# A change to a kernel

A Trainium2 kernel in Tile for eight cores. Each change is traced through the code before it is run; then its result is given, and at the end why.

## The inputs

From the reference program:

~~~python
kernel_name = 'mk_adaln_d1_jaxref_r4_1663d6'
~~~

The reference program's inputs, by name, type and shape, before any split over the cores:

~~~text
L0_attn_hidden_states: bfloat16 [2, 2048, 512]
L0_attn_in_proj_w: bfloat16 [2048, 512]
L0_attn_conv_w: bfloat16 [1024, 1, 4]
L0_attn_conv_b: bfloat16 [1024]
L0_attn_x_proj_w: bfloat16 [160, 1024]
L0_attn_dt_proj_w: bfloat16 [1024, 128]
L0_attn_dt_proj_b: bfloat16 [1024]
L0_attn_A_log: bfloat16 [1024, 16]
L0_attn_D: bfloat16 [1024]
L0_attn_out_proj_w: bfloat16 [512, 1024]
L0_ffn_factors: bfloat16 [8, 512, 512]
L0_ffn_bias: bfloat16 [512]
L0_c: bfloat16 [2, 512]
L0_wmod: bfloat16 [512, 3072]
~~~

## The kernel

This version passes the check below.

~~~python
from contextlib import ExitStack
import numpy as np
import concourse.bass as bass
from concourse import mybir
BF = mybir.dt.bfloat16
F32 = mybir.dt.float32
AF = mybir.ActivationFunctionType
ALU = mybir.AluOpType
GROUPS = [list(range(8))]
W8 = ("core_a", "core_b", "hbm")
P = 128
NST = 16
EPS = 1e-5
NCH = 4
TC = 512
H = 256
NG = NCH * NST
WARM = 5
def input_shard_spec():
    return {
        "L0_attn_hidden_states": ("core_a", None, None),
        "L0_attn_x_proj_w": (None, W8),
        "L0_attn_dt_proj_w": (W8, None),
        "L0_attn_dt_proj_b": (W8,),
        "L0_attn_A_log": (W8, None),
        "L0_attn_D": (W8,),
        "L0_attn_out_proj_w": (None, W8),
        "L0_ffn_factors": (None, W8, None),
        "L0_wmod": (None, W8),
    }
def kernel(tc, ins, outs):
    nc = tc.nc
    x = ins["L0_attn_hidden_states"]
    out = outs[0]
    table_np = np.zeros((8, 4), np.float32)
    for r in range(8):
        table_np[r, r // 4] = 1.0
        table_np[r, 2] = 0.0 if r % 4 == 0 else 1.0
    table_dram = nc.inline_tensor(table_np, name="core_table")
    with ExitStack() as es:
        const = es.enter_context(tc.sbuf_pool(name="const", bufs=1))
        work = es.enter_context(tc.sbuf_pool(name="work", bufs=2))
        small = es.enter_context(tc.sbuf_pool(name="small", bufs=4))
        bcp = es.enter_context(tc.sbuf_pool(name="bcp", bufs=2))
        scp = es.enter_context(tc.sbuf_pool(name="scp", bufs=3))
        psm = es.enter_context(tc.psum_pool(name="psm", bufs=3))
        psb = es.enter_context(tc.psum_pool(name="psb", bufs=2))
        psy = es.enter_context(tc.psum_pool(name="psy", bufs=1))
        es.enter_context(tc.manual_schedule())
        open_colls = []
        ncoll = [0]
        def exchange(dst, src, **word):
            while open_colls:
                yield
            open_colls.append(1)
            ncoll[0] += 1
            with tc.collective(replica_groups=GROUPS, shared_outs=[dst], sems=1, stream=f"x{ncoll[0] % 4}") as cc:
                yield
                (recv,) = cc.sems
                inc = cc.remote_dma_broadcast_einops(dst, src, remote_sem=recv, **word)
                cc.wait_inc(recv, inc, acquire=[dst])
            open_colls.pop()
            yield
        def gather(dst, src, pat="R p f -> S p R f"):
            return exchange(dst, src, repeat=pat)
        def a2a(dst, src, pat="R p S f -> S p R f"):
            return exchange(dst, src, rearrange=pat)
        def run(g):
            for _ in g:
                pass
        zero1 = const.tile([P, 1], F32, name="zero1")
        nc.vector.memset(zero1[:], 0.0)
        warm = const.tile([P, 1], F32, name="warm")
        nc.scalar.activation(warm[:], zero1[:], AF.Silu)
        ones = const.tile([P, P], F32, name="ones")
        nc.gpsimd.memset(ones[:], 1.0)
        ident = const.tile([P, P], BF, name="ident")
        nc.gpsimd.affine_select(out=ident[:], in_=ones[:], pattern=[[1, P]], base=0, channel_multiplier=-1,
                                compare_op=ALU.is_equal, fill=0.0)
        cmod = const.tile([8, P], BF, name="cmod")
        nc.scalar.dma_start(out=cmod[:], in_=ins["L0_c"][:, :].rearrange("b (k p) -> (b k) p", p=P))
        wmod = bcp.tile([P, 4, 384], BF, name="wmod", tag="Ct")
        nc.sync.dma_start(out=wmod[:], in_=ins["L0_wmod"][:, :].rearrange("(k p) n -> p k n", p=P))
        convb = const.tile([8, P], BF, name="convb")
        nc.scalar.dma_start(out=convb[:], in_=ins["L0_attn_conv_b"][:].rearrange("(k p) -> k p", p=P))
        convw = const.tile([P, 8, 4], BF, name="convw")
        nc.scalar.dma_start(out=convw[:], in_=ins["L0_attn_conv_w"][:, :, :].rearrange("(k p) o t -> p k (o t)", p=P))
        winh = [bcp.tile([P, 4, 512], BF, name=f"winh{i}", tag="Bt") for i in range(2)]
        w_in = ins["L0_attn_in_proj_w"]
        def load_wh(i):
            nc.sync.dma_start(out=winh[i // 2][:, 2 * (i % 2):2 * (i % 2) + 2, :],
                              in_=w_in[i * 256:(i + 1) * 256, :].rearrange("(e p) h -> p e h", p=P))
        load_wh(0)
        pid = nc.sync.partition_id()
        q = pid % 4
        win = bcp.tile([P, 512], BF, name="win", tag="Ct")
        xr = [const.tile([P, 512], BF, name=f"xr{c}") for c in range(NCH)]
        def load_x(c):
            nc.sync.dma_start(out=xr[c][:], in_=x[0, bass.ds(q * P + c * TC, P), :])
        xh = const.tile([P, 512], BF, name="xh")
        nc.vector.memset(xh[:], 0.0)
        x4 = x[0].rearrange("(c t) h -> c t h", c=NCH)
        t0 = (q * P + 509) % 512
        nc.sync.dma_start(out=xh[0:3, :], in_=x4[0, bass.ds(t0, 3), :])
        nc.sync.dma_start(out=xh[3:12, :], in_=x4[bass.ds((q + 3) // 4, 3), bass.ds(t0, 3), :])
        load_x(0)
        tab = const.tile([P, 4], F32, name="tab")
        nc.sync.dma_start(out=tab[:], in_=table_dram[bass.ds(pid, 1), :].rearrange("a b -> (a b)").partition_broadcast(P))
        for i in range(1, 4):
            load_wh(i)
        wxp0 = const.tile([P, P], BF, name="wxp0")
        nc.sync.dma_start(out=wxp0[:], in_=ins["L0_attn_x_proj_w"][0:P, :])
        wxp1 = const.tile([32, P], BF, name="wxp1")
        nc.sync.dma_start(out=wxp1[:], in_=ins["L0_attn_x_proj_w"][P:160, :])
        nc.sync.dma_start(out=win[:], in_=w_in[bass.ds(pid * P + 1024, P), :])
        load_x(1)
        dtw = const.tile([P, P], BF, name="dtw")
        nc.sync.dma_start(out=dtw[:], in_=ins["L0_attn_dt_proj_w"][:, :])
        dtb = const.tile([1, P], BF, name="dtb")
        nc.sync.dma_start(out=dtb[:], in_=ins["L0_attn_dt_proj_b"][:].rearrange("(o p) -> o p", o=1))
        alog = const.tile([P, NST], BF, name="alog")
        nc.sync.dma_start(out=alog[:], in_=ins["L0_attn_A_log"][:, :])
        dvec = const.tile([P, 1], BF, name="dvec")
        nc.sync.dma_start(out=dvec[:], in_=ins["L0_attn_D"][:].rearrange("(p o) -> p o", o=1))
        load_x(2)
        load_x(3)
        wout = const.tile([P, 4, P], BF, name="wout")
        nc.sync.dma_start(out=wout[:], in_=ins["L0_attn_out_proj_w"][:, :].rearrange("(k p) e -> p k e", p=P))
        biasr = const.tile([1, 512], BF, name="biasr")
        nc.sync.dma_start(out=biasr[:], in_=ins["L0_ffn_bias"][:].rearrange("(o e) -> o e", o=1))
        epst = const.tile([P, 1], F32, name="epst")
        nc.gpsimd.memset(epst[:], EPS)
        nhalf = const.tile([P, 1], F32, name="nhalf")
        nc.gpsimd.memset(nhalf[:], -0.5)
        onesb = const.tile([16, P], BF, name="onesb")
        S = [const.tile([P, 4, 2, H + 2], BF, name=f"S{g}") for g in range(2)]
        for g in range(2):
            nc.gpsimd.memset(S[g][:, :, :, 0:1], 0.0)
        carry = const.tile([P, NST, 2, 1], BF, name="carry")
        nc.gpsimd.memset(carry[:], 0.0)
        nc.gpsimd.memset(onesb[:], 1.0)
        onesr = const.tile([1, TC], BF, name="onesr")
        nc.gpsimd.memset(onesr[:], 1.0)
        def ln_stats(src, rows, on_pool):
            st = small.tile([P, 6], F32, name="st")
            nc.vector.bn_stats(st[:rows], src)
            mvt = small.tile([P, 2], F32, name="mvt")
            nc.vector.bn_aggr(mvt[:rows], st[:rows])
            rs = small.tile([P, 1], F32, name="rs")
            if on_pool:
                ve = small.tile([P, 1], F32, name="ve")
                nc.gpsimd.tensor_tensor(out=ve[:rows], in0=mvt[:rows, 1:2], in1=epst[:rows], op=ALU.add)
                nc.gpsimd.tensor_tensor(out=rs[:rows], in0=ve[:rows], in1=nhalf[:rows], op=ALU.pow)
            else:
                lv = small.tile([P, 1], F32, name="ve")
                nc.scalar.activation(lv[:rows], mvt[:rows, 1:2], AF.Ln, bias=epst[:rows])
                nc.scalar.activation(rs[:rows], lv[:rows], AF.Exp, scale=-0.5)
            return mvt, rs
        def normalize(src, rows, dst, st):
            nc.vector.tensor_scalar(out=dst, in0=src, scalar1=st[0][:rows, 0:1], scalar2=st[1][:rows],
                                    op0=ALU.subtract, op1=ALU.mult)
        WT = [work.tile([P, 8, 512], BF, name=f"WT{a}", tag=f"WT{a}", bufs=1) for a in range(2)]
        wt_my = work.tile([P, 512], BF, name="wt_my", tag="xn0", bufs=1)
        mods = const.tile([P, 6], F32, name="mods")
        modall = const.tile([P, 8, 6], F32, name="modall")
        gmod = gather(modall[:], mods[:])
        next(gmod)
        def transpose_w(src, pool_, tag):
            tp = pool_.tile([P, 512], BF, name="tpw", tag=tag)
            for k in range(4):
                nc.tensor.transpose(tp[:, k * P:(k + 1) * P], src[:, k * P:(k + 1) * P], ident[:])
            return tp
        def make_wt(e):
            tp = transpose_w(winh[e // 4][:, e % 4, :], psy, "yp")
            if e % 2:
                nc.scalar.activation(WT[0][:, e, :], tp[:], AF.Copy)
            else:
                nc.vector.tensor_copy(WT[0][:, e, :], tp[:])
        ctp = psm.tile([P, 8], BF, name="ctp", tag="mm")
        nc.tensor.transpose(ctp[:], cmod[:], ident[0:8, 0:8])
        csil = const.tile([P, 8], BF, name="csil")
        nc.scalar.activation(csil[:], ctp[:], AF.Silu)
        cbp = psm.tile([P, 8], BF, name="cbp", tag="mm")
        nc.tensor.transpose(cbp[:], convb[:], ident[0:8, 0:8])
        cbt = const.tile([P, 8], F32, name="cbt")
        nc.vector.tensor_copy(cbt[:], cbp[:])
        modp = psm.tile([P, 3, 2], F32, name="modp", tag="mm")
        for j in range(3):
            for k in range(4):
                nc.tensor.matmul(modp[:, j, :], lhsT=wmod[:, k, j * P:(j + 1) * P],
                                 rhs=csil[:, k::4], start=(k == 0), stop=(k == 3))
        nc.vector.tensor_copy(mods[:], modp[:].rearrange("p j b -> p (j b)"))
        run(gmod)
        make_wt(0)
        make_wt(1)
        xn0 = work.tile([P, 512], BF, name="xn0", bufs=1, tag="xn1")
        mv0 = const.tile([P, 2, 2], F32, name="mv0")
        for i, src in enumerate((xh, xr[0])):
            st = small.tile([P, 6], F32, name="st")
            nc.vector.bn_stats(st[:], src[:])
            if i == 1:
                make_wt(2)
            nc.vector.bn_aggr(mv0[:, i, :], st[:])
        ve0 = const.tile([P, 2], F32, name="ve0")
        nc.gpsimd.tensor_tensor(out=ve0[:], in0=mv0[:, :, 1], in1=epst[:].to_broadcast([P, 2]), op=ALU.add)
        rs0 = const.tile([P, 2], F32, name="rs0")
        nc.gpsimd.tensor_tensor(out=rs0[:], in0=ve0[:], in1=nhalf[:].to_broadcast([P, 2]), op=ALU.pow)
        make_wt(3)
        convwf = const.tile([P, 32], F32, name="convwf")
        nc.vector.tensor_copy(convwf[:], convw[:].rearrange("p k t -> p (k t)"))
        cdiag = work.tile([P, 32, P], BF, name="cdiag", tag="OR", bufs=1)
        def conv_diag(i):
            if i % 4 < 2:
                nc.vector.tensor_scalar(out=cdiag[:, i, :], in0=ident[:], scalar1=convwf[:, i:i + 1], scalar2=None, op0=ALU.mult)
            elif i % 4 == 2:
                nc.scalar.activation(cdiag[:, i, :], ident[:], AF.Copy, scale=convwf[:, i:i + 1])
            else:
                nc.gpsimd.tensor_tensor(out=cdiag[:, i, :], in0=ident[:], in1=convwf[:, i:i + 1].to_broadcast([P, P]), op=ALU.mult)
        for i in range(4):
            conv_diag(i)
        make_wt(4)
        normalize(xr[0][:], P, xn0[:], (mv0[:, 1, :], rs0[:, 1:2]))
        normalize(xh[:], P, xh[:], (mv0[:, 0, :], rs0[:, 0:1]))
        tx = psm.tile([P, 4, P], BF, name="tx", tag="mm")
        for k in range(4):
            nc.tensor.transpose(tx[:, k, :], xn0[:, k * P:(k + 1) * P], ident[:])
        th = psm.tile([P, 4, 12], BF, name="th", tag="po", bufs=1)
        for k in range(4):
            nc.tensor.transpose(th[:, k, :], xh[0:12, k * P:(k + 1) * P], ident[0:12, 0:12])
        XPT = const.tile([P, 8, 160], BF, name="XPT")
        xp_my = const.tile([P, 160], BF, name="xp_my")
        mv3 = modall[:].rearrange("p r (j b) -> p (r j) b", b=2)
        mtmp = const.tile([P, 24], F32, name="mtmp")
        nc.vector.tensor_scalar(out=mtmp[:], in0=mv3[:, :, 0], scalar1=tab[:, 0:1], scalar2=None, op0=ALU.mult)
        m = const.tile([P, 24], F32, name="m")
        nc.vector.scalar_tensor_tensor(out=m[:], in0=mv3[:, :, 1], scalar=tab[:, 1:2], in1=mtmp[:], op0=ALU.mult, op1=ALU.add)
        ca1 = const.tile([P, 4], F32, name="ca1")
        nc.vector.tensor_scalar(out=ca1[:], in0=m[:, 4:8], scalar1=1.0, scalar2=None, op0=ALU.add)
        sa, sb = m[:, 0:4], m[:, 12:16]
        w = P + 3
        hTs = {(0,): const.tile([P, 4, 1, w], BF, name="hT0"),
               (1,): const.tile([P, 4, 1, w], BF, name="hT1"),
               (2,): const.tile([P, 4, 1, w], BF, name="hT2"),
               (3,): const.tile([P, 4, 1, w], BF, name="hT3")}
        thv = th[:].rearrange("p k (c f) -> p k c f", f=3)
        def modulate(eng_scalar, dst, src, k):
            if eng_scalar:
                nc.scalar.activation(dst, src, AF.Identity, scale=ca1[:, k:k + 1], bias=sa[:, k:k + 1])
            else:
                nc.vector.tensor_scalar(out=dst, in0=src, scalar1=ca1[:, k:k + 1], scalar2=sa[:, k:k + 1], op0=ALU.mult, op1=ALU.add)
        h0 = hTs[(0,)]
        for k in range(4):
            modulate(k % 2, h0[:, k, 0, 3:w], tx[:, k, :], k)
            modulate(not k % 2, h0[:, k, :, 0:3], thv[:, k, 0:1, :], k)
        nc.vector.tensor_scalar(out=h0[:, :, 0, 0:3], in0=h0[:, :, 0, 0:3], scalar1=tab[:, 2:3], scalar2=None, op0=ALU.mult)
        pwarm = psy.tile([P, TC], F32, name="pwarm", tag="yp")
        for _ in range(WARM):
            nc.tensor.matmul(pwarm[:], lhsT=ident[:], rhs=xr[0][:], start=True, stop=True)
        UA, GA, DL, BC = [None] * NCH, [None] * NCH, [None] * NCH, [None] * NCH
        def deint(ap):
            return ap.rearrange("p t (j two) -> p t two j", two=2)
        def par_out(ap):
            return ap.rearrange("p t (two j) -> p t two j", two=2)
        def inproj(chs, e, ):
            nt = len(chs)
            pp = psm.tile([P, nt, w], F32, name="ph", tag="mm")
            for k in range(4):
                nc.tensor.matmul(pp[:], lhsT=WT[0][:, e, k * P:(k + 1) * P], rhs=hTs[chs][:, k, :, :], start=(k == 0), stop=(k == 3))
            return pp
        def evac_h(chs, e, pp, dve):
            hp = work.tile([P, len(chs), w], BF, name=f"hp{len(chs)}", bufs=3)
            if dve:
                nc.vector.tensor_copy(hp[:], pp[:])
            else:
                nc.scalar.activation(hp[:], pp[:], AF.Copy)
            return hp
        def conv(chs, e, hp, pool_, tag):
            pc = pool_.tile([P, len(chs), P], F32, name="pc", tag=tag)
            for t in range(4):
                nc.tensor.matmul(pc[:], lhsT=cdiag[:, e * 4 + t, :], rhs=hp[:, :, t:t + P], start=(t == 0), stop=(t == 3))
            return pc
        def evac_u(u, e, pc, silu):
            nc.scalar.activation(par_out(u[:, e]), deint(pc[:]), AF.Silu if silu else AF.Identity, bias=cbt[:, e:e + 1])
        def send_tile(nt, name):
            return work.tile([P, 8, nt, P], BF, name=name, tag=f"ugs{nt}", bufs=3 - nt)
        def recv_tile(nt, name):
            return const.tile([P, 8, nt, P], BF, name=name)
        step = [-1]
        def short(shape, dt_, name):
            po_free = 0 <= step[0] < 38
            return psm.tile(shape, dt_, name=name, tag="po" if po_free else "mm", bufs=1 if po_free else 3)
        def fl(t):
            return t[:].rearrange("p r t f -> p r (t f)")
        def xproj(chs, u):
            nt = len(chs)
            dl = work.tile([P, nt * P], BF, name="dl", bufs=1)
            bc = work.tile([32, nt * P], BF, name="bc", bufs=1)
            pd = psm.tile([P, nt, P], F32, name="pd", tag="mm")
            for e in range(8):
                nc.tensor.matmul(pd[:], lhsT=XPT[:, e, 0:P], rhs=u[:, e], start=(e == 0), stop=(e == 7))
            pb = psm.tile([32, nt, P], F32, name="pb", tag="mm")
            for e in range(8):
                nc.tensor.matmul(pb[:], lhsT=XPT[:, e, P:160], rhs=u[:, e], start=(e == 0), stop=(e == 7))
            yield
            nc.scalar.activation(dl[:], pd[:].rearrange("p t f -> p (t f)"), AF.Copy)
            nc.scalar.activation(bc[:], pb[:].rearrange("p t f -> p (t f)"), AF.Copy)
            yield dl, bc
        def send_dl_bc(chs, dl, bc):
            nt = len(chs)
            DLt = recv_tile(nt, f"DL{chs[0]}")
            yield from gather(fl(DLt), dl[:])
            BCd = nc.dram_tensor(f"BC{chs[0]}", [32, nt * 2, 8, 64], BF)
            yield from gather(BCd[:, :, :, :], bc[:].rearrange("p (t j) -> p t j", j=64), "R p t j -> S p t R j")
            for t, c in enumerate(chs):
                DL[c] = DLt[:, :, t, :]
                BC[c] = BCd[:, 2 * t:2 * t + 2, :, :].rearrange("n t r j -> n t (r j)")
        def send_u(chs, u):
            Ut = recv_tile(len(chs), f"U{chs[0]}")
            yield from a2a(fl(Ut), fl(u))
            for t, c in enumerate(chs):
                UA[c] = Ut[:, :, t, :]
        def send_g(chs, gt):
            Gt = recv_tile(len(chs), f"G{chs[0]}")
            yield from a2a(fl(Gt), fl(gt))
            for t, c in enumerate(chs):
                GA[c] = Gt[:, :, t, :]
        def front_now(chs, u, raw, side):
            pps, pcs = {}, {}
            for e in range(2):
                pps[e] = inproj(chs, e)
            for e in range(9):
                if e < 8:
                    hp = evac_h(chs, e, pps.pop(e), raw or e % 2 == 0)
                    if e < 6:
                        pps[e + 2] = inproj(chs, e + 2)
                    side(e)
                    pcs[e] = conv(chs, e, hp, psb, "pb2")
                if e > 0:
                    pc = pcs.pop(e - 1)
                    evac_u(u, e - 1, pc, True)
        c0, c1 = (0,), (1,)
        sts, xns = {}, {}
        gG = gather(WT[1][:], wt_my[:])
        gX = gather(XPT[:], xp_my[:])
        def ln_late(c, e):
            if e == 0:
                sts[c] = ln_stats(xr[c][:], P, True)
            else:
                xns[c] = work.tile([P, 512], BF, name=f"xn{c}", tag=f"xn{c % 2}", bufs=1)
                normalize(xr[c][:], P, xns[c][:], sts[c])
        def side0(e):
            if e < 7:
                for i in range(4 * e + 4, 4 * e + 8):
                    conv_diag(i)
            if e < 3:
                make_wt(5 + e)
            if e == 3:
                side0.tpx = psy.tile([P, 160], BF, name="tpx", tag="yp")
                nc.tensor.transpose(side0.tpx[:, 0:P], wxp0[:], ident[:])
                nc.tensor.transpose(side0.tpx[:, P:160], wxp1[:], ident[0:32, 0:32])
            if e == 5:
                nc.vector.tensor_copy(xp_my[:], side0.tpx[:])
                run(gX)
                next(gG)
                side0.tp = transpose_w(win, psy, "yp")
            if e == 7:
                nc.vector.tensor_copy(wt_my[:], side0.tp[:])
                run(gG)
        u0 = send_tile(1, "u0")
        next(gX)
        front_now(c0, u0, False, side0)
        ln_late(1, 0)
        ln_late(1, 1)
        xg = xproj(c0, u0)
        next(xg)
        dl, bc = next(xg)
        run(send_dl_bc(c0, dl, bc))
        run(send_u(c0, u0))
        tx1 = psm.tile([P, 4, P], BF, name="tx", tag="mm")
        for k in range(4):
            nc.tensor.transpose(tx1[:, k, :], xns[1][:, k * P:(k + 1) * P], ident[:])
        modulate(0, hTs[c1][:, 0, :, 0:3], thv[:, 0, 1:2, :], 0)
        for k in range(4):
            if k:
                modulate(0, hTs[c1][:, k, :, 0:3], thv[:, k, 1:2, :], k)
            modulate(1, hTs[c1][:, k, 0, 3:w], tx1[:, k, :], k)
        nc.vector.tensor_scalar(out=m[:, 16:20], in0=m[:, 16:20], scalar1=1.0, scalar2=None, op0=ALU.add)
        cb1 = m[:, 16:20]
        gvs = {}
        for nm, i0 in (("ga", 8), ("gb", 20)):
            g_ = m[:, i0:i0 + 4]
            sg = const.tile([P, 4], F32, name=nm + "s")
            nc.vector.tensor_scalar(out=sg[:], in0=g_, scalar1=0.0, scalar2=2.0, op0=ALU.is_ge, op1=ALU.mult)
            ab = const.tile([P, 4], F32, name=nm + "a")
            nc.vector.scalar_tensor_tensor(out=ab[:], in0=g_, scalar=-1.0, in1=g_, op0=ALU.mult, op1=ALU.max)
            nc.vector.tensor_scalar(out=ab[:], in0=ab[:], scalar1=0.25, scalar2=None, op0=ALU.max)
            gv = const.tile([P, 4], F32, name=nm + "v")
            nc.vector.scalar_tensor_tensor(out=gv[:], in0=sg[:], scalar=-1.0, in1=ab[:], op0=ALU.add, op1=ALU.mult)
            gvs[nm] = gv
        aneg = const.tile([P, NST], F32, name="aneg")
        tp = psm.tile([P, P], BF, name="tpd", tag="mm")
        nc.tensor.transpose(tp[:], dtw[:], ident[:])
        dtwt = const.tile([P, P], BF, name="dtwt")
        nc.vector.tensor_copy(dtwt[:], tp[:])
        dvf = const.tile([P, 1], F32, name="dvf")
        nc.vector.tensor_copy(dvf[:], dvec[:])
        ddiag = const.tile([P, P], BF, name="ddiag")
        nc.vector.tensor_scalar(out=ddiag[:], in0=ident[:], scalar1=dvf[:], scalar2=None, op0=ALU.mult)
        def pview(ap):
            return ap.rearrange("p r (t j) -> p t r j", t=2)
        chunk = [dict() for _ in range(NCH)]
        def prep(c):
            d = chunk[c]
            while DL[c] is None:
                yield
            DLv = pview(DL[c])
            dt = work.tile([P, 2, TC], F32, name="dt")
            e1 = work.tile([P, 2, TC], F32, name="e1", bufs=1)
            def v_():
                pd = short([P, TC], F32, "pdt")
                nc.tensor.matmul(pd[:], lhsT=dtb[:], rhs=onesr[:], start=True, stop=False)
                nc.tensor.matmul(pd[:], lhsT=dtwt[:], rhs=DLv[:, v_.par], start=False, stop=True)
                return pd
            for v_.par in range(2):
                nc.scalar.activation(e1[:, v_.par, :], v_()[:], AF.Abs)
                yield
            if c > 0:
                nc.scalar.activation(e1[:], e1[:], AF.Exp, scale=-1.0)
                yield
                nc.scalar.activation(e1[:], e1[:], AF.Ln, bias=1.0)
                yield
                yield
            else:
                for par in range(2):
                    nc.scalar.activation(e1[:, par, :], e1[:, par, :], AF.Exp, scale=-1.0)
                    nc.scalar.activation(e1[:, par, :], e1[:, par, :], AF.Ln, bias=1.0)
            for v_.par in range(2):
                nc.vector.scalar_tensor_tensor(out=dt[:, v_.par, :], in0=v_()[:], scalar=0.0, in1=e1[:, v_.par, :], op0=ALU.max, op1=ALU.add)
                if c > 0:
                    yield
            dts = work.tile([P, TC], F32, name="dts")
            nc.vector.tensor_tensor(out=dts[:], in0=dt[:, 0, :], in1=dt[:, 1, :], op=ALU.add)
            while UA[c] is None:
                yield
            U = pview(UA[c])
            dtu = work.tile([P, 2, TC], BF, name="dtu")
            nc.vector.tensor_tensor(out=dtu[:].rearrange("p t (r j) -> p t r j", j=64), in0=dt[:].rearrange("p t (r j) -> p t r j", j=64), in1=U, op=ALU.mult)
            d.update(dt=dt, dts=dts, dtu=dtu, U=U)
            yield
        def side1(e):
            if e in (0, 1):
                ln_late(e + 2, 0)
            if e in (2, 3):
                ln_late(e, 1)
            if e >= 5:
                next(pg0)
        u1 = send_tile(1, "u1")
        pg0 = prep(0)
        front_now(c1, u1, True, side1)
        nc.scalar.preload_act_table_set("natural_log_exp_and_others")
        nc.scalar.activation(aneg[:], alog[:], AF.Exp)
        nc.vector.tensor_scalar(out=aneg[:], in0=aneg[:], scalar1=-1.0, scalar2=None, op0=ALU.mult)
        run(pg0)
        xg1 = xproj(c1, u1)
        next(xg1)
        for k in range(4):
            for c in (2, 3):
                modulate(0, hTs[(c,)][:, k, :, 0:3], thv[:, k, c:c + 1, :], k)
        def prep_q0(c):
            d = chunk[c]
            bs = small.tile([16, TC], BF, name="bs", bufs=1)
            nc.sync.dma_start(out=bs[:], in_=BC[c][0:16, 0, :])
            cs = small.tile([16, TC], BF, name="cs", bufs=1)
            nc.sync.dma_start(out=cs[:], in_=BC[c][16:32, 0, :])
            yield
            yield
            bcm = small.tile([16, TC], BF, name="bcm", bufs=1)
            nc.gpsimd.tensor_tensor(out=bcm[:], in0=bs[:], in1=cs[:], op=ALU.mult)
            pq = short([P, TC], F32, "pq")
            yield
            nc.tensor.matmul(pq[:], lhsT=onesb[:], rhs=bcm[:], start=True, stop=True)
            q0 = work.tile([P, TC], BF, name="q0")
            nc.scalar.activation(q0[:], pq[:], AF.Copy)
            yield
            nc.gpsimd.tensor_tensor(out=q0[:], in0=q0[:], in1=d["dtu"][:, 0, :], op=ALU.mult)
            d["q0"] = q0
            yield
        def silu_run(*tiles):
            for t_ in tiles:
                f = t_[:].rearrange("p e t f -> p (e t f)")
                nc.scalar.activation(f, f, AF.Silu)
            nc.scalar.preload_act_table_set("natural_log_exp_and_others")
        raw = [()]
        def front(chs):
            nt = len(chs)
            hT = hTs[chs]
            prev = None
            for k in range(5):
                cur = None
                if k < 4:
                    cur = psm.tile([P, nt, P], BF, name="tph", tag="mm")
                    for t, c in enumerate(chs):
                        nc.tensor.transpose(cur[:, t, :], xns[c][:, k * P:(k + 1) * P], ident[:])
                if k > 0:
                    modulate(1, hT[:, k - 1, :, 3:w], prev[:], k - 1)
                prev = cur
                yield
            u = send_tile(nt, f"u{chs[0]}")
            pps, hps, pcs = {}, {}, {}
            for e in range(10):
                if 1 <= e <= 8:
                    hps[e - 1] = evac_h(chs, e - 1, pps.pop(e - 1), False)
                if e >= 3:
                    evac_u(u, e - 3, pcs.pop(e - 3), False)
                if e < 8:
                    pps[e] = inproj(chs, e)
                if e >= 2:
                    pcs[e - 2] = conv(chs, e - 2, hps.pop(e - 2), psm, "mm")
                yield
            evac_u(u, 7, pcs.pop(7), False)
            yield
            silu_run(*raw[0], u)
            raw[0] = ()
            yield
            xg = xproj(chs, u)
            next(xg)
            yield
            yield
            dl, bc = next(xg)
            yield
            yield from send_dl_bc(chs, dl, bc)
            yield from send_u(chs, u)
        def send1():
            dl, bc = next(xg1)
            yield
            yield from send_dl_bc(c1, dl, bc)
            yield from send_u(c1, u1)
        def gates(chs):
            gt = send_tile(2, f"g{chs[0]}")
            prev = None
            for e in range(9):
                if e > 0:
                    nc.scalar.activation(par_out(gt[:, e - 1]), deint(prev[:]), AF.Copy)
                if e == 8:
                    break
                pp = prev = psm.tile([P, 2, P], F32, name="pg", tag="mm")
                for t, c in enumerate(chs):
                    for k in range(4):
                        nc.tensor.matmul(pp[:, t, :], lhsT=WT[1][:, e, k * P:(k + 1) * P], rhs=hTs[(c,)][:, k, 0, 3:w], start=(k == 0), stop=(k == 3))
                yield
            raw[0] = (gt,)
            while raw[0]:
                yield
            yield from send_g(chs, gt)
        wts = {}
        def out_prep():
            tp = short([P, 512], BF, "tpo")
            for k in range(4):
                nc.tensor.transpose(tp[:, k * P:(k + 1) * P], wout[:, k, :], ident[:])
            wo_my = work.tile([P, 512], BF, name="wo_my", tag="xn0", bufs=1)
            nc.scalar.activation(wo_my[:], tp[:], AF.Copy)
            WOF = const.tile([P, 12, 512], BF, name="WOF")
            WO, WF = WOF[:, 0:8], WOF[:, 8:12]
            yield from gather(WO, wo_my[:])
            wts.update(WO=WO, WF=WF)
            def gate_row(nm):
                gv = gvs[nm]
                dg = work.tile([P, 4, P], F32, name="dg", bufs=1)
                for k in range(4):
                    nc.gpsimd.tensor_tensor(out=dg[:, k, :], in0=ident[:], in1=gv[:, k:k + 1].to_broadcast([P, P]), op=ALU.mult)
                    if k % 2:
                        yield
                rp = short([P, 512], F32, "rp")
                for k in range(4):
                    nc.tensor.matmul(rp[:, k * P:(k + 1) * P], lhsT=ones[:], rhs=dg[:, k, :], start=True, stop=True)
                row = work.tile([P, 512], BF, name=nm + "row", bufs=1)
                nc.scalar.activation(row[:], rp[:], AF.Copy)
                yield row
            for row in gate_row("ga"):
                yield
            for e in range(8):
                nc.gpsimd.tensor_tensor(out=WO[:, e, :], in0=WO[:, e, :], in1=row[:], op=ALU.mult)
                yield
            fac = work.tile([64, 8, 512], BF, name="fac", tag="OR", bufs=1)
            nc.sync.dma_start(out=fac[:], in_=ins["L0_ffn_factors"][:, :, :].rearrange("r p e -> p r e"))
            for row in gate_row("gb"):
                yield
            pf = short([64, 512], F32, "pf")
            for r in range(8):
                nc.tensor.matmul(pf[:], lhsT=ident[0:64, 0:64], rhs=fac[:, r, :], start=(r == 0), stop=(r == 7))
            wf_my = work.tile([64, 512], BF, name="wf_my", tag="xn0", bufs=1)
            nc.scalar.activation(wf_my[:], pf[:], AF.Copy, scale=float(8 ** -0.5))
            WFd = nc.dram_tensor("WFd", [8, 64, 512], BF)
            yield from gather(WFd[:, :, :], wf_my[:], "R p f -> S R p f")
            yield
            nc.sync.dma_start(out=WF, in_=WFd[:, :, :].rearrange("(k t) p e -> (t p) k e", t=2))
            yield
            br = const.tile([1, 512], BF, name="br")
            nc.vector.tensor_tensor(out=br[:], in0=biasr[:], in1=row[0:1, :], op=ALU.mult)
            for k in range(4):
                nc.gpsimd.tensor_tensor(out=WF[:, k, :], in0=WF[:, k, :], in1=row[:], op=ALU.mult)
                yield
            wts.update(br=br)
        def send_y(c):
            YR = work.tile([P, 8, P], BF, name="YR")
            chunk[c]["YR"] = YR
            yield from a2a(YR[:], chunk[c]["ys"][:])
        def out_phase(c):
            YR = chunk[c]["YR"]
            last = c == NCH - 1
            po = psm.tile([P, 512], F32, name="po", tag="mm" if c == 1 else "po", bufs=3 if c == 1 else 1)
            nc.tensor.matmul(po[:], lhsT=ident[:], rhs=xr[c][:], start=True, stop=False)
            for e in range(8):
                nc.tensor.matmul(po[:], lhsT=YR[:, e, :], rhs=wts["WO"][:, e, :], start=False, stop=(e == 7))
            yield
            yield
            mvt, rs = ln_stats(po[:], P, True)
            nm = small.tile([P, 1], F32, name="nm")
            nc.gpsimd.tensor_tensor(out=nm[:], in0=mvt[:, 0:1], in1=rs[:], op=ALU.mult)
            nc.gpsimd.tensor_tensor(out=nm[:], in0=zero1[:], in1=nm[:], op=ALU.subtract)
            yield
            yield
            xn2 = work.tile([P, 512], BF, name="xn2", bufs=1)
            nc.scalar.activation(xn2[:], po[:], AF.Identity, scale=rs[:], bias=nm[:])
            yield
            yield
            h2 = work.tile([P, 4, P], BF, name="h2", bufs=1)
            tp = psm.tile([P, 4, P], BF, name="tp2", tag="mm")
            for k in range(4):
                nc.tensor.transpose(tp[:, k, :], xn2[:, k * P:(k + 1) * P], ident[:])
            for k in range(4):
                if last and k % 2:
                    nc.vector.tensor_scalar(out=h2[:, k, :], in0=tp[:, k, :], scalar1=cb1[:, k:k + 1], scalar2=sb[:, k:k + 1], op0=ALU.mult, op1=ALU.add)
                else:
                    nc.scalar.activation(h2[:, k, :], tp[:, k, :], AF.Identity, scale=cb1[:, k:k + 1], bias=sb[:, k:k + 1])
            yield
            nc.tensor.matmul(po[:], lhsT=onesb[0:1, :], rhs=wts["br"][:], start=False, stop=False, skip_group_check=True)
            for k in range(4):
                nc.tensor.matmul(po[:], lhsT=h2[:, k, :], rhs=wts["WF"][:, k, :], start=False, stop=(k == 3), skip_group_check=True)
            yield
            ot = work.tile([P, 512], BF, name="ot", bufs=1)
            if last:
                nc.vector.tensor_copy(ot[:, 0:H], po[:, 0:H])
                nc.scalar.activation(ot[:, H:TC], po[:, H:TC], AF.Copy)
            else:
                nc.scalar.activation(ot[:], po[:], AF.Copy)
            OR = work.tile([P, 8, 512], BF, name="OR", tag=("OR", "WT0", "WT1", "OR")[c], bufs=1)
            yield from gather(OR[:], ot[:])
            yield
            for b in range(2):
                nc.sync.dma_start(out=out[b, c * TC:(c + 1) * TC, :].rearrange("(q p) h -> p q h", p=P), in_=OR[:, 4 * b:4 * b + 4, :])
            yield
        Bts, Cts, As, Bs, Zs, yps = {}, {}, {}, {}, {}, {}
        def load_b(k):
            if 2 * k < NG:
                c, n = divmod(2 * k, NST)
                Bts[k] = bcp.tile([P, 2, 2, TC], BF, name="Bt", tag="Bt")
                nc.sync.dma_start(out=Bts[k][:], in_=BC[c][n:n + 2].partition_broadcast(P))
        def load_c(k):
            if 2 * k < NG:
                c, n = divmod(2 * k, NST)
                Cts[k] = bcp.tile([P, 2, 2, TC], BF, name="Ct", tag="Ct")
                nc.sync.dma_start(out=Cts[k][:], in_=BC[c][16 + n:18 + n].partition_broadcast(P))
        def exps(g):
            if g >= NG:
                return
            c, n = divmod(g, NST)
            d = chunk[c]
            assert "dt" in d, (g, [t[1].__name__ for t in tasks])
            a01 = scp.tile([P, 2, TC], BF, name="a01", bufs=5)
            nc.scalar.activation(a01[:], d["dt"][:], AF.Exp, scale=aneg[:, n:n + 1])
            a2 = scp.tile([P, TC], F32, name="a2", bufs=4)
            nc.scalar.activation(a2[:], d["dts"][:], AF.Exp, scale=aneg[:, n:n + 1])
            As[g] = (a01, a2)
        def input_b(g):
            if g >= NG:
                return
            c, n = divmod(g, NST)
            b = scp.tile([P, 2, TC], BF, name="b")
            nc.vector.tensor_tensor(out=b[:], in0=chunk[c]["dtu"][:], in1=Bts[g // 2][:, g % 2], op=ALU.mult)
            Bs[g] = b
        def input_p(g):
            if g >= NG:
                return
            b = Bs[g]
            pr = scp.tile([P, TC], BF, name="pr", bufs=2)
            nc.vector.tensor_tensor(out=pr[:], in0=As[g][0][:, 1, :], in1=b[:, 0, :], op=ALU.mult)
            pb2 = psb.tile([P, TC], F32, name="pb2")
            nc.tensor.matmul(pb2[:], lhsT=ident[:], rhs=b[:, 1, :], start=True, stop=False)
            nc.tensor.matmul(pb2[:], lhsT=ident[:], rhs=pr[:], start=False, stop=True)
            Bs[g] = pb2
        def scan(g):
            c, n = divmod(g, NST)
            s = S[n // 4 % 2]
            a2 = As[g][1]
            pb2 = Bs.pop(g)
            for bb in range(2):
                sl = slice(bb * H, (bb + 1) * H)
                nc.vector.tensor_tensor_scan(out=s[:, n % 4, bb, 1:H + 1], data0=a2[:, sl], data1=pb2[:, sl],
                                             initial=s[:, n % 4, bb, 0:1], op0=ALU.mult, op1=ALU.add)
        def outputs(g):
            c, n = divmod(g, NST)
            s = S[n // 4 % 2]
            a01 = As.pop(g)[0]
            z = scp.tile([P, 2, TC], BF, name="z", bufs=4)
            Ct = Cts[g // 2]
            tail = g >= NG - 2
            ez = nc.vector if tail else nc.gpsimd
            ez.tensor_tensor(out=z[:, 1, :].rearrange("p (b h) -> p b h", b=2), in0=s[:, n % 4, :, 1:H + 1],
                                    in1=Ct[:, g % 2, 1, :].rearrange("p (b h) -> p b h", b=2), op=ALU.mult)
            w_ = scp.tile([P, 2, H], BF, name="w")
            nc.vector.tensor_tensor(out=w_[:], in0=a01[:, 0, :].rearrange("p (b h) -> p b h", b=2), in1=s[:, n % 4, :, 0:H], op=ALU.mult)
            ez = nc.vector if g == NG - 1 else nc.gpsimd
            ez.tensor_tensor(out=z[:, 0, :], in0=w_[:].rearrange("p b h -> p (b h)"), in1=Ct[:, g % 2, 0, :], op=ALU.mult)
            if n % 4 == 3 and c < NCH - 1:
                nc.gpsimd.tensor_copy(carry[:, n - 3:n + 1], s[:, :, :, H:H + 1])
            if g % 4 == 1 and 4 <= g + 3 < NG:
                k = (g + 3) // 4 % 4
                nc.gpsimd.tensor_copy(S[k % 2][:, :, :, 0:1], carry[:, 4 * k:4 * k + 4])
            Zs[g] = z
        def accumulate(g):
            if g < 0 or g >= NG:
                return
            c, n = divmod(g, NST)
            d = chunk[c]
            if n == 0:
                yps[c] = psy.tile([P, 2, TC], F32, name="yp")
                for par in range(2):
                    nc.tensor.matmul(yps[c][:, par, :], lhsT=ddiag[:], rhs=d["U"][:, par], start=True, stop=False)
                nc.tensor.matmul(yps[c][:, 0, :], lhsT=ident[:], rhs=d["q0"][:], start=False, stop=False)
            z = Zs.pop(g)
            for par in (1, 0):
                nc.tensor.matmul(yps[c][:, par, :], lhsT=ident[:], rhs=z[:, par, :], start=False, stop=(n == NST - 1))
        def finish_y(c):
            ys = work.tile([P, 8, P], BF, name="ys", bufs=1)
            ysv = ys[:].rearrange("p r (j t) -> p t r j", t=2)
            ypv = yps[c][:].rearrange("p t (r j) -> p t r j", j=64)
            if c < NCH - 1:
                nc.vector.tensor_tensor(out=ysv, in0=ypv, in1=pview(GA[c]), op=ALU.mult)
            else:
                for par in (1, 0):
                    nc.vector.tensor_tensor(out=ysv[:, par], in0=ypv[:, par], in1=pview(GA[c])[:, par], op=ALU.mult)
            chunk[c]["ys"] = ys
        LAG = 3
        tasks = []
        TASKS = [
            (0, 2, lambda: prep_q0(0)),
            (0, 2, send1),
            (0, lambda g: 2 if g < 1 or g > 15 else 1, lambda: front((2,))),
            (5, lambda g: 2 if g > 13 else 1, lambda: gates((0, 1))),
            (5, 1, lambda: prep(1)),
            (13, 1, lambda: prep_q0(1)),
            (19, 1, lambda: send_y(0)),
            (21, 1, lambda: prep(2)),
            (19, 1, out_prep),
            (18, lambda g: 2 if g < 19 or g > 33 else 1, lambda: front((3,))),
            (24, lambda g: 2 if g > 32 else 1, lambda: gates((2, 3))),
            (29, 1, lambda: prep_q0(2)),
            (35, 1, lambda: send_y(1)),
            (36, 1, lambda: prep(3)),
            (39, 1, lambda: out_phase(0)),
            (45, 1, lambda: prep_q0(3)),
            (47, 1, lambda: out_phase(1)),
            (51, 1, lambda: send_y(2)),
            (54, lambda g: 1 if g < 61 else 3, lambda: out_phase(2)),
        ]
        load_b(0)
        load_c(0)
        load_b(1)
        load_c(1)
        exps(0)
        exps(1)
        input_b(0)
        input_p(0)
        input_b(1)
        load_b(2)
        exps(2)
        for g in range(NG):
            for start, rate, make in TASKS:
                if start == g:
                    tasks.append((rate, make()))
            step[0] = g
            input_b(g + 2)
            if g % 2 == 1:
                load_b((g + 1) // 2 + 2)
            accumulate(g - LAG)
            for t in list(tasks):
                for _ in range(t[0](g) if callable(t[0]) else t[0]):
                    if next(t[1], "end") == "end":
                        tasks.remove(t)
                        break
            exps(g + 3)
            scan(g)
            if g == 0:
                input_p(1)
            input_p(g + 2)
            outputs(g)
            if g % 2 == 1:
                load_c(g // 2 + 2)
            if g % NST == LAG - 1 and g > NST:
                finish_y(g // NST - 1)
        for t in tasks:
            run(t[1])
        for g in range(NG - LAG, NG):
            accumulate(g)
        finish_y(NCH - 1)
        run(send_y(NCH - 1))
        run(out_phase(NCH - 1))
~~~

## The check

Each version is built for the chip and then run in the instruction-level simulator with its race detector on. The run must end, and the outputs must be finite and agree with the reference within bounds. A version can fail by a data race, a semaphore race, a deadlock, NaN or inf, wrong values, a read of memory that it has not written, or a refusal by the build. The simulator fills memory that was never written with NaN and refuses most reads of bytes that still belong to an earlier tile. Tile gives a tile its slot at its first write; tiles of one tag take their slots in the order in which the code first writes them, while other ready work may be reordered; a deadlock over slots is found when the kernel is built.

## Change 1, to the kernel above

~~~diff
--- before.py
+++ after.py
@@ -60,7 +60,6 @@
                 inc = cc.remote_dma_broadcast_einops(dst, src, remote_sem=recv, **word)
                 cc.wait_inc(recv, inc, acquire=[dst])
             open_colls.pop()
-            yield
         def gather(dst, src, pat="R p f -> S p R f"):
             return exchange(dst, src, repeat=pat)
         def a2a(dst, src, pat="R p S f -> S p R f"):
@@ -309,10 +308,11 @@
             nt = len(chs)
             DLt = recv_tile(nt, f"DL{chs[0]}")
             yield from gather(fl(DLt), dl[:])
+            for t, c in enumerate(chs):
+                DL[c] = DLt[:, :, t, :]
             BCd = nc.dram_tensor(f"BC{chs[0]}", [32, nt * 2, 8, 64], BF)
             yield from gather(BCd[:, :, :, :], bc[:].rearrange("p (t j) -> p t j", j=64), "R p t j -> S p t R j")
             for t, c in enumerate(chs):
-                DL[c] = DLt[:, :, t, :]
                 BC[c] = BCd[:, 2 * t:2 * t + 2, :, :].rearrange("n t r j -> n t (r j)")
         def send_u(chs, u):
             Ut = recv_tile(len(chs), f"U{chs[0]}")
@@ -421,23 +421,40 @@
                 nc.tensor.matmul(pd[:], lhsT=dtb[:], rhs=onesr[:], start=True, stop=False)
                 nc.tensor.matmul(pd[:], lhsT=dtwt[:], rhs=DLv[:, v_.par], start=False, stop=True)
                 return pd
-            for v_.par in range(2):
-                nc.scalar.activation(e1[:, v_.par, :], v_()[:], AF.Abs)
-                yield
-            if c > 0:
+            def plus(par, v):
+                nc.vector.scalar_tensor_tensor(out=dt[:, par, :], in0=v[:], scalar=0.0, in1=e1[:, par, :], op0=ALU.max, op1=ALU.add)
+            if c == 0:
+                for v_.par in range(2):
+                    nc.scalar.activation(e1[:, v_.par, :], v_()[:], AF.Abs)
+                    yield
+                for v_.par in range(2):
+                    e1p = e1[:, v_.par, :]
+                    nc.scalar.activation(e1p, e1p, AF.Exp, scale=-1.0)
+                    nc.scalar.activation(e1p, e1p, AF.Ln, bias=1.0)
+                    plus(v_.par, v_())
+            else:
+                v_.par = 0
+                v = v_()
+                yield
+                nc.scalar.activation(e1[:, 0, :], v[:], AF.Abs)
+                v_.par = 1
+                v = v_()
+                yield
+                nc.scalar.activation(e1[:, 1, :], v[:], AF.Abs)
+                yield
                 nc.scalar.activation(e1[:], e1[:], AF.Exp, scale=-1.0)
                 yield
                 nc.scalar.activation(e1[:], e1[:], AF.Ln, bias=1.0)
                 yield
-                yield
-            else:
-                for par in range(2):
-                    nc.scalar.activation(e1[:, par, :], e1[:, par, :], AF.Exp, scale=-1.0)
-                    nc.scalar.activation(e1[:, par, :], e1[:, par, :], AF.Ln, bias=1.0)
-            for v_.par in range(2):
-                nc.vector.scalar_tensor_tensor(out=dt[:, v_.par, :], in0=v_()[:], scalar=0.0, in1=e1[:, v_.par, :], op0=ALU.max, op1=ALU.add)
-                if c > 0:
-                    yield
+                v_.par = 0
+                v = v_()
+                yield
+                plus(0, v)
+                v_.par = 1
+                v = v_()
+                yield
+                plus(1, v)
+                yield
             dts = work.tile([P, TC], F32, name="dts")
             nc.vector.tensor_tensor(out=dts[:], in0=dt[:, 0, :], in1=dt[:, 1, :], op=ALU.add)
             while UA[c] is None:
@@ -476,8 +493,9 @@
             yield
             bcm = small.tile([16, TC], BF, name="bcm", bufs=1)
             nc.gpsimd.tensor_tensor(out=bcm[:], in0=bs[:], in1=cs[:], op=ALU.mult)
+            yield
+            yield
             pq = short([P, TC], F32, "pq")
-            yield
             nc.tensor.matmul(pq[:], lhsT=onesb[:], rhs=bcm[:], start=True, stop=True)
             q0 = work.tile([P, TC], BF, name="q0")
             nc.scalar.activation(q0[:], pq[:], AF.Copy)
@@ -519,12 +537,12 @@
                 yield
             evac_u(u, 7, pcs.pop(7), False)
             yield
-            silu_run(*raw[0], u)
+            silu_run(u, *raw[0])
             raw[0] = ()
+            yield
             yield
             xg = xproj(chs, u)
             next(xg)
-            yield
             yield
             dl, bc = next(xg)
             yield
@@ -559,46 +577,47 @@
                 nc.tensor.transpose(tp[:, k * P:(k + 1) * P], wout[:, k, :], ident[:])
             wo_my = work.tile([P, 512], BF, name="wo_my", tag="xn0", bufs=1)
             nc.scalar.activation(wo_my[:], tp[:], AF.Copy)
+            yield
+            fac = work.tile([P, 4, 512], BF, name="fac", bufs=1)
+            for i in range(2):
+                nc.sync.dma_start(out=fac[64 * i:64 * i + 64], in_=ins["L0_ffn_factors"][4 * i:4 * i + 4, :, :].rearrange("r p e -> p r e"))
+            id2 = const.tile([P, 64], BF, name="id2")
+            nc.gpsimd.tensor_tensor(out=id2[:], in0=ident[:, 0:64], in1=ident[:, 64:P], op=ALU.add)
             WOF = const.tile([P, 12, 512], BF, name="WOF")
             WO, WF = WOF[:, 0:8], WOF[:, 8:12]
             yield from gather(WO, wo_my[:])
             wts.update(WO=WO, WF=WF)
-            def gate_row(nm):
-                gv = gvs[nm]
-                dg = work.tile([P, 4, P], F32, name="dg", bufs=1)
+            dgs, rows = {}, {}
+            for nm in ("ga", "gb"):
+                dgs[nm] = work.tile([P, 4, P], F32, name="dg", bufs=2)
                 for k in range(4):
-                    nc.gpsimd.tensor_tensor(out=dg[:, k, :], in0=ident[:], in1=gv[:, k:k + 1].to_broadcast([P, P]), op=ALU.mult)
+                    nc.gpsimd.tensor_tensor(out=dgs[nm][:, k, :], in0=ident[:], in1=gvs[nm][:, k:k + 1].to_broadcast([P, P]), op=ALU.mult)
                     if k % 2:
                         yield
+            pf = short([64, 512], F32, "pf")
+            for r in range(4):
+                nc.tensor.matmul(pf[:], lhsT=id2[:], rhs=fac[:, r, :], start=(r == 0), stop=(r == 3))
+            wf_my = work.tile([64, 512], BF, name="wf_my", tag="xn0", bufs=1)
+            nc.scalar.activation(wf_my[:], pf[:], AF.Copy, scale=float(8 ** -0.5))
+            yield
+            for nm in ("ga", "gb"):
                 rp = short([P, 512], F32, "rp")
                 for k in range(4):
-                    nc.tensor.matmul(rp[:, k * P:(k + 1) * P], lhsT=ones[:], rhs=dg[:, k, :], start=True, stop=True)
-                row = work.tile([P, 512], BF, name=nm + "row", bufs=1)
-                nc.scalar.activation(row[:], rp[:], AF.Copy)
-                yield row
-            for row in gate_row("ga"):
-                yield
-            for e in range(8):
-                nc.gpsimd.tensor_tensor(out=WO[:, e, :], in0=WO[:, e, :], in1=row[:], op=ALU.mult)
-                yield
-            fac = work.tile([64, 8, 512], BF, name="fac", tag="OR", bufs=1)
-            nc.sync.dma_start(out=fac[:], in_=ins["L0_ffn_factors"][:, :, :].rearrange("r p e -> p r e"))
-            for row in gate_row("gb"):
-                yield
-            pf = short([64, 512], F32, "pf")
-            for r in range(8):
-                nc.tensor.matmul(pf[:], lhsT=ident[0:64, 0:64], rhs=fac[:, r, :], start=(r == 0), stop=(r == 7))
-            wf_my = work.tile([64, 512], BF, name="wf_my", tag="xn0", bufs=1)
-            nc.scalar.activation(wf_my[:], pf[:], AF.Copy, scale=float(8 ** -0.5))
+                    nc.tensor.matmul(rp[:, k * P:(k + 1) * P], lhsT=ones[:], rhs=dgs[nm][:, k, :], start=True, stop=True)
+                rows[nm] = work.tile([P, 512], BF, name=nm + "row", bufs=1)
+                nc.scalar.activation(rows[nm][:], rp[:], AF.Copy)
+                yield
             WFd = nc.dram_tensor("WFd", [8, 64, 512], BF)
             yield from gather(WFd[:, :, :], wf_my[:], "R p f -> S R p f")
-            yield
-            nc.sync.dma_start(out=WF, in_=WFd[:, :, :].rearrange("(k t) p e -> (t p) k e", t=2))
-            yield
+            for e in range(8):
+                nc.gpsimd.tensor_tensor(out=WO[:, e, :], in0=WO[:, e, :], in1=rows["ga"][:], op=ALU.mult)
+                if e == 3:
+                    nc.sync.dma_start(out=WF, in_=WFd[:, :, :].rearrange("(k t) p e -> (t p) k e", t=2))
+                yield
             br = const.tile([1, 512], BF, name="br")
-            nc.vector.tensor_tensor(out=br[:], in0=biasr[:], in1=row[0:1, :], op=ALU.mult)
+            nc.gpsimd.tensor_tensor(out=br[:], in0=biasr[:], in1=rows["gb"][0:1, :], op=ALU.mult)
             for k in range(4):
-                nc.gpsimd.tensor_tensor(out=WF[:, k, :], in0=WF[:, k, :], in1=row[:], op=ALU.mult)
+                nc.gpsimd.tensor_tensor(out=WF[:, k, :], in0=WF[:, k, :], in1=rows["gb"][:], op=ALU.mult)
                 yield
             wts.update(br=br)
         def send_y(c):
@@ -745,16 +764,16 @@
         tasks = []
         TASKS = [
             (0, 2, lambda: prep_q0(0)),
+            (5, 1, lambda: prep(1)),
+            (21, 1, lambda: prep(2)),
             (0, 2, send1),
-            (0, lambda g: 2 if g < 1 or g > 15 else 1, lambda: front((2,))),
-            (5, lambda g: 2 if g > 13 else 1, lambda: gates((0, 1))),
-            (5, 1, lambda: prep(1)),
+            (0, lambda g: 2 if g < 1 else 1, lambda: front((2,))),
+            (5, 1, lambda: gates((0, 1))),
             (13, 1, lambda: prep_q0(1)),
             (19, 1, lambda: send_y(0)),
-            (21, 1, lambda: prep(2)),
-            (19, 1, out_prep),
-            (18, lambda g: 2 if g < 19 or g > 33 else 1, lambda: front((3,))),
-            (24, lambda g: 2 if g > 32 else 1, lambda: gates((2, 3))),
+            (18, 1, out_prep),
+            (17, lambda g: 2 if g < 21 else 1, lambda: front((3,))),
+            (19, 1, lambda: gates((2, 3))),
             (29, 1, lambda: prep_q0(2)),
             (35, 1, lambda: send_y(1)),
             (36, 1, lambda: prep(3)),
~~~

### Trace

1. The diff, hunk by hunk.
 - `exchange` loses its last `yield`.
 - `DL[c]` is set before the BC gather.
 - `prep` for c>0 holds the PSUM tile `v` across a yield.
 - `prep_q0` gains a step and moves `short`.
 - `silu_run` swaps its operands, and a yield in `front` moves.
 - `out_prep` is reordered: `fac` becomes [P,4,512] under its own tag, `id2` is new, `dg` gets bufs=2, `br` goes to gpsimd.
 - `TASKS` gets new starts and rates.

2. Can dropping the yield reopen a collective too early? `open_colls.pop()` follows the `with` exit, and the next `exchange` appends again. The holder advances each trip, so waiters are only delayed. `run(send_dl_bc(c0, dl, bc))` already emits two exchanges back to back, since its yields emit nothing. Closed.

3. Is `DL` published too soon? Its gather ends with `wait_inc(recv, inc, acquire=[dst])` before the assignment. The BC gather writes a different buffer. Closed.

4. front((2,)) does two steps at g=0, then one, so step = g+2. Five steps cover transposes, ten the e loop, step 16 the last `evac_u`, step 17 `silu_run`, at g=15. gates((0,1)) starts at 5 and sets `raw` on its ninth step, g=13. `raw` is therefore present at 15, and `send_g` opens at 15 and closes at 16. `finish_y(0)` at 18 finds GA.

5. front((3,)): g=17..20 give steps 1 to 8, then step = g-12, so `silu_run` is at g=29. gates((2,3)) starts at 19 and sets `raw` at 27. At 19 it reads hTs[(3,)]. The front task stands earlier in the list and does steps 5 and 6 that trip; step 5 writes k=3, the last modulate. Closed by list order.

6. Collective calendar: front(2) runs xproj at 17, dl at 18, opens DL at 19, BC at 20, U at 21, ends at 22. out_prep waits 19 to 21, opens WO at 22, closes at 23; send_y(0) runs 23 to 24. gates((2,3)) holds 29 to 30, out_prep's WFd 31 to 32, front(3) 33 to 36, send_y(1) 36 to 37. No cycle.

7. Does prep finish before the `assert "dt" in d`? It now takes nine steps. prep(1): 5 to 13, and `exps(16)` comes after the tasks of g=13. prep(2): DL[2] set at 20, steps 21 to 29, `exps(32)` at 29 after tasks. prep(3): DL[3] at 34, steps 36 to 44, `exps(48)` at 45. The first two meet with no spare trip, but they meet.

8. prep_q0 has six steps. c=0 at rate 2 ends at g=2, and `accumulate(0)` is at 3. c=1 starts 13, ends 18, used at 19. c=2 ends 34, used at 35; c=3 ends 50, used at 51. `dtu` is ready at 13, 29 and 44. BC[2] is set at 21 and `load_b` first needs it at 27; BC[3] at 35 against 43.

9. out_prep: dg pairs at 23 to 26, `pf` at 27, rows at 28 and 29, WFd done at 32 with e=0, hence e=7 at 39. out_phase(0) starts at 39 and multiplies with `wts["WO"]` in its first step, but out_prep is earlier in the list, so all eight slices are scaled by then. WF's load is emitted at 35, before the WF multiplies at 40 to 43. `br` enters `wts` at 44, and out_phase(0) reads it on its eighth step, 46.

10. Values: `id2[p,j]` is 1 where p mod 64 = j. Four K=128 matmuls over `fac` with r=0..3 on partitions 0-63 and r=4..7 on 64-127 give the same sum of eight. Both halves are written by the two DMAs. gpsimd reads only SBUF for `id2` and `br`, so the Trainium skill's rule that it cannot touch PSUM is kept.

11. Space: fac adds 4096 bytes, dg 2048, id2 128. Summed roughly: const 66016, work 78176, small 3712, bcp 16384, scp 37888, about 202176 bytes. The Trainium skill's SBUF page leaves about 208 KiB (212992), so some 10 KiB remain.

12. Tag "po" has one buffer. Can `pf` deadlock against prep(2)'s held `v`? At 26 prep writes `v`; at 27 out_prep, earlier in the list, emits `pf`, and only later that trip does `plus(0, v)` read `v`. PE waits on DVE. `plus` needs `v` (older on PE) and `e1` (Ln at 25); the DVE work before it, such as `input_b(29)`, needs only older PE and ACT work. So DVE reaches `plus`, `pf` runs, ACT's `wf_my` frees it, then the second `v`. At 28 `rp` meets `plus(1, v)` likewise: ACT stalls on the row copy, while DVE needs `exps(29)` and `exps(30)` from before it. No cycle.

13. Tag "mm" has three buffers. At 17 front(2) holds pd and pb while front(3) emits two `tph` tiles, four in all. The second waits either for `modulate` on ACT, which reads the first `tph`, or at worst for the dl copy, first on ACT among g=18's tasks. Neither depends on that second tile; `exps(20)` between needs only `scan(16)` and older work. In the e loop, ACT readers precede the allocations, leaving pp, pc and pg. Closed.

14. Slot reuse: `wo_my` and `wf_my` follow xns[2] in xn0; `gt` is reused from g=19, after the send at 16; u3 takes u1's slot, sent by g=2. `OR` loses fac and now passes from cdiag straight to OR(0). prep(0), in the c==0 branch, keeps its three next calls, with `pps` empty at e=7.

15. Weighing: no write lands after its reader, and counts meet exactly at 13, 29 and 39. The riskiest access is `pf` taking the single "po" slot while `v` awaits its reader; the line closing it is `plus(0, v)` on DVE, which depends on nothing after `pf`. A slot refusal at build is the residual risk. The forecast is a pass.

Verdict before the run: it passes the check (chance of passing: 73 in 100).

### Result

The version passed the check.

## Why change 1 passed

A near version deadlocked:

~~~text
concourse.bass_interp.DeadlockException: Deadlock detected!
Tile fac_1536 (needed by I-1537, InstDMACopy from kernel.py::582) is waiting for a slot of tag 'OR' of pool 'work' (bufs=1); all of that tag's slots are held by cdiag_260.
Tile a2_1870 (needed by I-1871, InstActivation from kernel.py::689) is waiting for a slot of tag 'a2' (without tag= or offset=, a tile's tag is its name) of pool 'scp' (bufs=4); all of that tag's slots are held by a2_1663, a2_1717, a2_1770, a2_1821.
If the tiles on a line above must be live at the same time, raise bufs= for their tag or give some of them another tag.
[cut]
~~~

From that version to this one:

~~~diff
--- before.py
+++ after.py
@@ -579,6 +579,9 @@
             nc.scalar.activation(wo_my[:], tp[:], AF.Copy)
             yield
-            fac = work.tile([64, 8, 512], BF, name="fac", tag="OR", bufs=1)
-            nc.sync.dma_start(out=fac[:], in_=ins["L0_ffn_factors"][:, :, :].rearrange("r p e -> p r e"))
+            fac = work.tile([P, 4, 512], BF, name="fac", bufs=1)
+            for i in range(2):
+                nc.sync.dma_start(out=fac[64 * i:64 * i + 64], in_=ins["L0_ffn_factors"][4 * i:4 * i + 4, :, :].rearrange("r p e -> p r e"))
+            id2 = const.tile([P, 64], BF, name="id2")
+            nc.gpsimd.tensor_tensor(out=id2[:], in0=ident[:, 0:64], in1=ident[:, 64:P], op=ALU.add)
             WOF = const.tile([P, 12, 512], BF, name="WOF")
             WO, WF = WOF[:, 0:8], WOF[:, 8:12]
@@ -593,6 +596,6 @@
                         yield
             pf = short([64, 512], F32, "pf")
-            for r in range(8):
-                nc.tensor.matmul(pf[:], lhsT=ident[0:64, 0:64], rhs=fac[:, r, :], start=(r == 0), stop=(r == 7))
+            for r in range(4):
+                nc.tensor.matmul(pf[:], lhsT=id2[:], rhs=fac[:, r, :], start=(r == 0), stop=(r == 3))
             wf_my = work.tile([64, 512], BF, name="wf_my", tag="xn0", bufs=1)
             nc.scalar.activation(wf_my[:], pf[:], AF.Copy, scale=float(8 ** -0.5))
~~~

The riskiest point is `fac`'s load, which `out_prep` (start 18) emits at g=19, on its second step. `cdiag` is still needed then. `front((3,))` reads it in `conv` through its fifteenth step, and with step = g-12 that is g=27.

The line that keeps it right is `fac = work.tile([P, 4, 512], BF, name="fac", bufs=1)`. It gives `fac` its own tag, so the DMA waits for no earlier tile's slot.

In the near version, `tag="OR", bufs=1` made that DMA wait for `cdiag`; the message names exactly this pair. The rest of the cycle is likely. It rests on each engine keeping program order, which the name `tc.manual_schedule()` suggests. Later `load_b` and `load_c` DMAs stand behind `fac` on the sync queue. `input_b(26)` at g=24 therefore lacks its Bt tile and holds DVE before `scan(24)`. The four `a2` slots stay full, `exps(28)` at g=25 blocks ACT, and the evacuation that feeds the last conv, at g=26, never comes. This fits the message's line on `a2_1870`.

The rule comes from the message and the code: a write into a one-slot tag must not be queued ahead of work that the previous holder's last reader needs. In the passing kernel, `fac` shared OR but was emitted after the WO multiplies (g=26 to 33), at g=34, while `cdiag`'s last conv was at g=31.

On a chip. No chip run of this version is shown, and a pass in the simulator leaves that open.

The trace in hindsight. The forecast was right. Step 14 came nearest: it saw that `OR` passes from `cdiag` straight to OR(0). It never set `fac`'s load at g=19 against the convs up to g=27, nor noted the sync queue behind it, so the place that could most easily break was not tested.

False in step 14: "`gt` is reused from g=19". The first write of `gt` is the `e > 0` copy on the second step of `gates((2, 3))`, g=20; the send at 16 is still earlier.

False in step 12: `input_b(29)` needs more than "older PE and ACT work". It reads the Bt tile that `load_b(14)` loads on the sync queue at g=23, which is the kind of wait the near version failed on. Also, before `plus(1, v)` DVE needs nothing later than `exps(29)`; `exps(30)` is first read by `input_p(30)`, which comes after it.

Recounted and right: the collective calendar, the nine steps of `prep`, the six of `prep_q0`, and 202176 bytes in all. The pass settles the doubts of steps 12 and 13 over "po" and "mm", and step 15's residual doubt over a slot refusal.

To carry over. When a DMA into a one-slot tag is moved earlier, find the trip of the previous tile's last reader, and check whether loads queued behind that DMA feed the engines which must reach that reader.
